# A change to a kernel

A Trainium2 kernel in Tile. Each change is traced through the code before it is run; then its result is given, and at the end why.

## The inputs

From the reference program:

~~~python
kernel_name = 'mk_sandwich_d1_jaxref_r4_19b08c'
~~~

The reference program's inputs, by name, type and shape:

~~~text
L0_attn_x: float32 [1, 2048, 512]
L0_attn_Wq: float32 [512, 512]
L0_attn_Wk: float32 [512, 512]
L0_attn_Wv: float32 [512, 512]
L0_attn_Wo: float32 [512, 512]
L0_attn_Wbeta: float32 [512, 16]
L0_attn_ln_w: float32 [16, 32]
L0_attn_ln_b: float32 [16, 32]
L0_attn_Wg1: float32 [512, 32]
L0_attn_Wg2: float32 [32, 512]
L0_attn_norm_w: float32 [512]
L0_ffn_gate_w: float32 [512, 1536]
L0_ffn_up_w: float32 [512, 1536]
L0_ffn_down_w: float32 [1536, 512]
L0_ffn_gate_scale: float32 [1536]
L0_ffn_up_scale: float32 [1536]
L0_ffn_down_scale: float32 [512]
~~~

## The kernel

This version passes the check below. Parts that the changes do not touch are left out, as marked.

~~~python
from contextlib import ExitStack
import numpy as np
import concourse.bass as bass
import concourse.tile as tile
from concourse import mybir
from concourse._compat import with_exitstack
F32 = mybir.dt.float32
F32R = mybir.dt.float32r
I32 = mybir.dt.int32
AF = mybir.ActivationFunctionType
ALU = mybir.AluOpType
AX = mybir.AxisListType
P = 128
T = 2048
D = 512
NH, DH, CH = 16, 32, 16
NF = 12
NB = T // P
NC = P // CH
NHALF = 4
FB = 512
_CONST = [("ident", 128), ("causal", 128), ("bsel", 16)]
_PARAM = [
    ("lw", 64), ("lb", 64), ("lwt", 4), ("lbt", 4), ("nwt", 4), ("gs", NF), ("us", NF), ("ds", D),
]
SW = 33
def _columns(spec):
    at, out = 0, {}
    for name, n in spec:
        out[name] = (at, at + n)
        at += n
    return out, at
def _constants():
    r = np.arange(P)
    v = {}
    v["ident"] = r[:, None] == r[None, :]
    v["causal"] = r[:, None] <= r[None, :]
    v["bsel"] = r[:, None] == 32 + np.arange(NH)[None, :]
    return np.concatenate([np.asarray(v[n], np.float32).reshape(P, w) for n, w in _CONST], axis=1)
HOP, SIDE_HOP, LOAD = 0.12, 0.5, 3.5
HB, TAIL, SKEW = 5, 4, 2
R_W = 1.0
R_PRE, R_SCO, R_POST = 0.0, 0.2, 1.4
class Event:
    def __init__(self):
        self.at = None
    def set(self, at):
        self.at = at
class Slots:
    def __init__(self, n):
        self.free = [0.0] * n
    def put(self, at):
        self.free.append(at)
class Sched:
    SLACK = {"PE": 0.3, "DVE": 0.3, "ACT": 0.35, "POOL": 0.0, "SP": 0.0}
    def __init__(self):
        self.engine = {"PE": 0.0, "DVE": 0.0, "ACT": 0.0, "POOL": 0.0, "SP": 0.0}
        self.tasks = []
        self.table = None
        self.now = 0.0
    def add(self, gen, rank, chain=False):
        task = dict(gen=gen, rank=rank, ready=self.now, last=None, chain=chain, need=None)
        self.tasks.append(task)
        self._advance(task, None)
    def _advance(self, task, value):
        try:
            task["req"] = task["gen"].send(value)
        except StopIteration:
            self.tasks.remove(task)
    def _settle(self):
        again = True
        while again:
            again = False
            for task in sorted(self.tasks, key=lambda t: t["rank"]):
                kind = task["req"][0]
                if kind == "wait" and task["req"][1].at is not None:
                    task["ready"] = max(task["ready"], task["req"][1].at)
                    task["last"] = None
# ... lines 79 to 88 left out
                elif kind == "take" and len(task["req"][1].free) >= task["req"][2]:
# ... lines 90 to 94 left out
                    again = True
    def _us(self, task):
        us, table = task["req"][2], task["req"][5]
        return us + (1.28 if table not in (None, self.table) else 0.0)
    def _start(self, task):
        eng = task["req"][1]
        hop = 0.0 if task["last"] in (None, eng) else HOP if task["chain"] else SIDE_HOP
        return max(self.engine[eng], task["ready"] + hop)
    def run(self):
        while True:
# ... lines 105 to 117 left out
            for eng in self.engine:
                mine = [(self._start(t), t) for t in ops if t["req"][1] == eng]
                fit = [
                    (s, t) for s, t in mine
                    if t["chain"] or eng not in need or s + self._us(t) <= need[eng] + self.SLACK[eng]
                ]
                if not fit:
                    continue
                first = min(s for s, _ in fit)
                s, t = min(((s, t) for s, t in fit if s <= first + 1e-9), key=lambda x: x[1]["rank"])
                if best is None or s < best[0]:
# ... lines 129 to 133 left out
            self.now = max(self.now, s)
            t["ready"] = s + dur + t["req"][4]
            t["last"] = eng
            self._advance(t, t["ready"])
def op(eng, us, need=None, late=0.0, table=None):
    return ("op", eng, us, need, late, table)
# ... lines 140 to 156 left out
):
    nc = tc.nc
    PSUM = bass.MemoryType.PSUM
    tt, ts, stt = nc.vector.tensor_tensor, nc.vector.tensor_scalar, nc.vector.scalar_tensor_tensor
    gtt, act, dma = nc.gpsimd.tensor_tensor, nc.scalar.activation, nc.sync.dma_start
    const = ctx.enter_context(tc.tile_pool(name="const", bufs=1))
    small = ctx.enter_context(tc.tile_pool(name="small", bufs=4))
    dram = ctx.enter_context(tc.tile_pool(name="dram", bufs=1, space=bass.MemoryType.DRAM))
    def rsqrt_parts(src, shape, scale, eps, pool, tag):
        yield op("DVE", 0.6)
        xs = pool.tile(shape, F32, tag=tag + "x", name=tag + "x")
        ts(xs, src, scale, eps, ALU.mult, ALU.add)
        yi = pool.tile(shape, I32, tag=tag + "i", name=tag + "i")
        ts(yi, xs.bitcast(I32), 1, None, ALU.logical_shift_right)
        ts(yi, yi, -1.0, 1597463007.0, ALU.mult, ALU.add)
        y = yi.bitcast(F32)
        for n in range(3):
            yield op("DVE", 0.6)
            t = pool.tile(shape, F32, tag=tag + "t", name=tag + "t")
            tt(t, xs, y, ALU.mult)
            stt(t, t, -0.5, y, ALU.mult, ALU.mult)
            z = pool.tile(shape, F32, tag=tag + f"y{n % 2}", name=tag + f"y{n}")
            stt(z, t, 1.5, y, ALU.add, ALU.mult)
            y = z
        return y
    eps5 = const.tile([P, 1], F32, tag="eps5", name="eps5")
    nc.vector.memset(eps5, 1e-5)
    eps6 = const.tile([P, 1], F32, tag="eps6", name="eps6")
    nc.vector.memset(eps6, 1e-6)
    xa = const.tile([P, NB, D], F32, tag="xa", name="xa")
# ... lines 187 to 191 left out
    cs = const.tile([P, cn], F32, tag="cs", name="cs")
    nc.scalar.dma_start(cs, cst)
    ps = const.tile([P, pn], F32, tag="ps", name="ps")
    nc.gpsimd.dma_start(ps, prm)
    def C(name):
        return cs[:, ccol[name][0] : ccol[name][1]]
    def V(name):
        return ps[:, pcol[name][0] : pcol[name][1]]
    ident, causal, bsel = C("ident"), C("causal"), C("bsel")
    nwt, gsc, usc, dsc = V("nwt"), V("gs"), V("us"), V("ds")
    w8d = [dram.tile([P, 3, D], F32, tag=f"w8d{f}", name=f"w8d{f}") for f in range(NF)]
    EARLY = 4
    keep = ctx.enter_context(tc.tile_pool(name="keep", bufs=1))
    p_gen = ctx.enter_context(tc.tile_pool(name="p_gen", bufs=5, space=PSUM))
    w8 = [keep.tile([P, 3, D], F32R, tag=f"w8_{f}", name=f"w8_{f}") if 3 <= f < EARLY else None for f in range(NF)]
    with ExitStack() as st1:
        st_p = ExitStack()
        w1 = st1.enter_context(tc.tile_pool(name="w1", bufs=1))
        b2 = st1.enter_context(tc.tile_pool(name="b2", bufs=2))
        b1 = st1.enter_context(tc.tile_pool(name="b1", bufs=1))
        sc = st1.enter_context(tc.tile_pool(name="sc", bufs=2))
        state = st1.enter_context(tc.tile_pool(name="state", bufs=3))
        p_kh = st_p.enter_context(tc.tile_pool(name="p_kh", bufs=1, space=PSUM))
        p_up = st_p.enter_context(tc.tile_pool(name="p_up", bufs=1, space=PSUM))
        def load_w(src, name, pool=keep):
            t = pool.tile([P, 4, D], F32, tag=name, name=name)
            dma(t, src.rearrange("(k p) n -> p k n", p=P))
            return t
        wk_s = load_w(wk, "wk_s")
        wv_s = load_w(wv, "wv_s")
        wgb_s = w1.tile([P, 4, 64], F32, tag="wgb_s", name="wgb_s")
        nc.scalar.dma_start(wgb_s, wgb[:, 0:64].rearrange("(k p) n -> p k n", p=P))
        wg2_s = w1.tile([64, D], F32, tag="wg2_s", name="wg2_s")
# ... lines 225 to 230 left out
        lwb = w1.tile([P, D], F32, tag="lwb", name="lwb")
        lbb = w1.tile([P, D], F32, tag="lbb", name="lbb")
# ... lines 233 to 239 left out
        kbs, krs, rows, zs = [], [], [], []
        lw3 = V("lw").rearrange("p (r e) -> p r e", r=2)
        for n in range(2):
            t = keep.tile([P, NC, 4, 64], F32, tag=f"kb{n}", name=f"kb{n}")
            nc.gpsimd.memset(t, 0.0)
            kbs.append(t)
            t = keep.tile([P, NHALF, 2, P], F32, tag=f"kr{n}", name=f"kr{n}")
            nc.gpsimd.memset(t, 0.0)
            krs.append(t)
            t = w1.tile([P, NHALF, 2, 8, SW], F32, tag=f"row{n}", name=f"row{n}")
            nc.vector.memset(t, 0.0)
            nc.vector.memset(t[:, :, :, 6, DH], 1e-6)
            for i in range(NHALF):
                nc.vector.memset(t[:, i, :, 0, :], 1.0 / DH)
                tt(t[:, i, :, 1, 0:DH], lw3, lw3, ALU.mult)
            rows.append(t)
            t = w1.tile([P, NHALF, 6, 2], F32, tag=f"z{n}", name=f"z{n}")
            nc.vector.memset(t, -float(DH))
            zs.append(t)
        nums = p_kh.tile([P, D], F32, tag="kh", name="kh")
        kh = nums[:, 0 : 2 * DH].rearrange("p (r e) -> p r e", r=2)
        ups = p_up.tile([P, 2, D], F32, tag="up", name="up")
        up = ups[:, :, 0 : 2 * DH]
        sched = Sched()
        gen, tables = Slots(5), Slots(1)
        ready = [Event() for _ in range(NB)]
        half_in = [Event() for _ in range(2 * NB)]
        half_out = [Event() for _ in range(2 * NB)]
        begun = [Event() for _ in range(NB)]
        vb_out = [Event() for _ in range(NB)]
        at_in = [Event() for _ in range(NB)]
        at_out = [Event() for _ in range(NB)]
        done = [Event() for _ in range(NB)]
        chain_end = Event()
        rounded = [Event() for _ in range(NF)]
        made = [Event() for _ in range(NB)]
        front = [Event() for _ in range(NB)]
        kr_in = [Event() for _ in range(2 * NB)]
        data = [{n: Event() for n in ("last_ot", "stored", "scored", "beta", "qt_in")} for _ in range(NB)]
        kc_d = [dram.tile([P, D], F32, tag=f"kc_d{n}", name=f"kc_d{n}") for n in range(2)]
        tg_d = [dram.tile([P, NH, SW], F32, tag=f"tg_d{n}", name=f"tg_d{n}") for n in range(2)]
        vb_d = [dram.tile([P, D], F32, tag=f"vb_d{n}", name=f"vb_d{n}") for n in range(2)]
        heads = [P, NH, DH]
        def by_head(ap):
            return ap.rearrange("p (h e) -> p h e", e=DH)
        def over(ap):
            return ap.unsqueeze(2).to_broadcast(heads)
        def head_rsqrt(src, scale, tag, newton=False):
            yield op("ACT", 0.65)
            sq = b2.tile([P, D], F32, tag="sq", name="sq")
            act(sq, src, AF.Square)
            yield op("DVE", 0.73)
            ss = small.tile([P, NH], F32, tag=tag + "s", name="ss")
            nc.vector.tensor_reduce(ss, by_head(sq), AX.X, ALU.add)
            if newton:
                return (yield from rsqrt_parts(ss, [P, NH], scale, 1e-6, small, tag + "n"))
            yield ("take", tables, 1)
            end = yield op("ACT", 0.3, table="sqrt")
            z = small.tile([P, NH], F32, tag=tag + "z", name="z")
            act(z, ss, AF.Sqrt, bias=eps6, scale=scale)
            tables.put(end)
            yield op("DVE", 0.28)
            r = small.tile([P, NH], F32, tag=tag + "r", name="r")
            nc.vector.reciprocal(r, z)
            return r
        def norm_row(src, tag, newton=False):
            yield op("DVE", 0.73)
            st = small.tile([P, 6], F32, tag=tag + "st", name="st")
            nc.vector.bn_stats(st, src)
            yield op("DVE", 0.18)
            mv = small.tile([P, 2], F32, tag=tag + "mv", name="mv")
            nc.vector.bn_aggr(mv, st)
            if newton:
                r = yield from rsqrt_parts(mv[:, 1:2], [P, 1], 1.0, 1e-5, small, tag + "n")
            else:
                yield ("take", tables, 1)
                end = yield op("ACT", 0.3, table="sqrt")
                z = small.tile([P, 1], F32, tag=tag + "z", name="z")
                act(z, mv[:, 1:2], AF.Sqrt, bias=eps5)
                tables.put(end)
                yield op("DVE", 0.4)
                r = small.tile([P, 1], F32, tag=tag + "r", name="r")
                nc.vector.reciprocal(r, z)
            nb = small.tile([P, 1], F32, tag=tag + "nb", name="nb")
            stt(nb, mv[:, 0:1], -1.0, r, ALU.mult, ALU.mult)
            return r, nb
        def turned(src, dst):
            yield ("take", gen, 1)
            yield op("PE", 0.6)
            pt = p_gen.tile([P, 4, P], F32, tag="gen", name="pt")
            for k in range(4):
                nc.tensor.transpose(pt[:, k, :], src[:, k * P : (k + 1) * P], ident)
            if dst is not None:
                end = yield op("ACT", 0.65)
                nc.scalar.copy(dst, pt)
                gen.put(end)
            return pt
        def product(lhs, rhs, name):
            yield ("take", gen, 1)
            pp = None
            for k in range(4):
                yield op("PE", 1.0)
                if pp is None:
                    pp = p_gen.tile([P, D], F32, tag="gen", name=name)
                nc.tensor.matmul(pp, lhsT=lhs[:, k, :], rhs=rhs[:, k, :], start=(k == 0), stop=(k == 3))
            return pp
        def pre(b):
            d = data[b]
            if b >= 2:
                yield ("wait", front[b - 2])
            r, nb = yield from norm_row(xa[:, b, :], "x")
            if b >= 1:
                yield ("wait", front[b - 1])
# ... lines 353 to 355 left out
            xn = b1.tile([P, D], F32, tag="xn", name="xn")
            act(xn, xa[:, b, :], AF.Identity, bias=nb, scale=r)
            xt = b2.tile([P, 4, P], F32, tag="xt", name="xt")
            yield from turned(xn, xt)
            d["xt"] = xt
            got_k = Event()
            sched.add(pre_sig(b, xt), rank=b + R_PRE + 0.1)
            sched.add(pre_v(b, xt, got_k), rank=b + R_PRE + 0.05)
            pk = yield from product(xt, wk_s, "pk")
            end = yield op("ACT", 0.65)
            kn = b2.tile([P, D], F32, tag="kn", name="kn")
# ... lines 367 to 379 left out
            if b >= 2:
                yield ("wait", begun[b - 1])
                yield ("wait", at_in[b - 2])
            pt = yield from turned(kn, None)
            yield op("ACT", 0.65)
            kt = b2.tile([P, 4, P], F32, tag="kt", name="kt")
            nc.scalar.copy(kt, pt)
            d["kt"] = kt
            for h in range(4):
                end = yield op("ACT", 0.6)
                sl = slice(32 * h, 32 * h + 32)
                nc.scalar.copy(
                    kbs[b % 2][sl, :, :, h * CH : (h + 1) * CH].rearrange("p n g c -> p g n c"),
                    pt[sl].rearrange("p g (n c) -> p g n c", c=CH),
                )
            gen.put(end)
            ready[b].set(end)
            yield ("wait", d["stored"])
            yield ("wait", d["scored"])
            made[b].set(end)
        def load_kr(b, half, stored):
            yield ("wait", stored)
            if b == 0 and half == 1:
                yield ("wait", data[b]["stored"])
            n = 2 * b + half
            if n >= 2:
                yield ("wait", half_out[n - 2])
            src = kc_d[b % 2].rearrange("(c n i) (r q e) -> q n c (i r) e", c=CH, n=2, r=2, q=8)
            dst = krs[n % 2].rearrange("p i r k -> p (i r) k")
            for q in range(8):
                t = yield op("SP", 0.6)
                sl, at = slice(CH * q, CH * q + CH), 32 * (q % 4)
                dma(dst[sl, :, at : at + DH], src[q, half])
            kr_in[n].set(t + LOAD)
        def pre_v(b, xt, got_k):
            d = data[b]
            pv = yield from product(xt, wv_s, "pv")
            if b:
                yield ("wait", data[b - 1]["stored"])
            end = yield op("ACT", 0.65)
            u = b1.tile([P, D], F32, tag="u", name="u")
# ... lines 421 to 430 left out
            m = small.tile([P, NH], F32, tag="tm", name="tm")
# ... lines 432 to 435 left out
            tg = b1.tile([P, NH, SW], F32, tag="tg", name="tg")
# ... lines 437 to 445 left out
            for half in range(2):
                sched.add(load_rows(b, half), rank=b + R_PRE - 1)
        def load_rows(b, half):
            n = 2 * b + half
            if n >= 2:
                yield ("wait", half_out[n - 2])
            row = rows[n % 2]
            t = yield op("SP", 0.6)
            src = tg_d[b % 2].rearrange("(n c i) (r q) e -> n q (c i r) e", c=CH, n=2, r=2)
            dma(row.rearrange("p i r s e -> p (i r) s e")[:, :, 2, :], src[half])
            yield ("at", t + LOAD)
            t = yield op("ACT", 0.25)
            nc.scalar.copy(zs[n % 2][:, :, 4, :], row[:, :, :, 2, DH])
            half_in[n].set(t)
        def pre_sig(b, xt):
# ... lines 461 to 463 left out
            for k in range(4):
                yield op("PE", 0.28)
                if pg is None:
                    pg = p_gen.tile([P, P], F32, tag="gen", name="pg")
                nc.tensor.matmul(pg[0:64, :], lhsT=wgb_s[:, k, :], rhs=xt[:, k, :], start=(k == 0), stop=(k == 3))
            end = yield op("ACT", 0.3)
            gb = b1.tile([64, P], F32, tag="gb", name="gb")
            nc.scalar.copy(gb, pg[0:64, :])
            gen.put(end)
            if b >= 1:
                yield ("wait", data[b - 1]["scored"])
            if b >= 3:
                yield ("wait", done[b - 3])
            yield ("take", gen, 3)
            yield op("PE", 0.28)
            pb = p_gen.tile([P, NH], F32, tag="gen", name="pb")
            nc.tensor.matmul(pb, lhsT=gb, rhs=bsel[0:64, :], start=True, stop=True)
            yield op("PE", 1.0)
            pgt = p_gen.tile([P, D], F32, tag="gen", name="pgt")
            nc.tensor.matmul(pgt, lhsT=gb, rhs=wg2_s, start=True, stop=True)
            pq = None
            for k in range(4):
                yield op("PE", 1.0)
                if pq is None:
                    pq = p_gen.tile([P, D], F32, tag="gen", name="pq")
                nc.tensor.matmul(pq, lhsT=xt[:, k, :], rhs=wq_s[:, k, :], start=(k == 0), stop=(k == 3))
            front[b].set(sched.now)
            sb = b2.tile([P, NH], F32, tag="sb", name="sb")
            sg = b2.tile([P, D], F32, tag="sg", name="sg", bufs=3)
            sq = b1.tile([P, D], F32, tag="sgq", name="sgq")
            yield ("take", tables, 1)
            yield ("rank", -5)
            yield op("ACT", 0.65, table="sig")
            act(sg, pgt, AF.Sigmoid)
            end = yield op("ACT", 0.3, table="sig")
            act(sb, pb, AF.Sigmoid)
            gen.put(end)
            gen.put(end)
            end = yield op("ACT", 0.65 + 1.5, table="sig")
            act(sq, pq, AF.Sigmoid)
            end -= 1.5
            act(small.tile([P, 1], F32, tag="back", name="back"), eps6, AF.Sqrt)
# ... lines 506 to 511 left out
            q = b2.tile([P, D], F32, tag="q", name="q", bufs=3)
            tt(q, pq, sq, ALU.mult)
            gen.put(end)
            qt = b2.tile([P, 4, P], F32, tag="qt", name="qt", bufs=3)
# ... lines 516 to 522 left out
        def scores(b):
            d = data[b]
            yield ("wait", ready[b])
            yield ("wait", d["qt_in"])
            if b:
                yield ("wait", at_out[b - 1])
            at = b1.tile([P, NH, P], F32, tag="at", name="at")
            yield ("take", gen, 4)
            pa = []
            for g in range(4):
                yield op("PE", 0.5)
                for h in range(4):
                    sl = slice(32 * h, 32 * h + 32)
                    if g == 0:
                        pa.append(p_gen.tile([P, 4, P], F32, tag="gen", name="pa"))
# ... lines 538 to 547 left out
        def mask(b, view, h):
            t = yield op("POOL", 1.35)
            gtt(view, view, causal.unsqueeze(1).to_broadcast([P, 4, P]), ALU.mult)
            if h == 3:
                at_in[b].set(t)
        def post(b):
# ... lines 554 to 561 left out
            vbt = b1.tile([P, D], F32, tag="vbt", name="vbt")
# ... lines 563 to 565 left out
            for g in range(4):
                yield op("PE", 0.4)
                if qh is None:
                    qh = p_gen.tile([P, 4, P], F32, tag="gen", name="qh")
# ... lines 570 to 584 left out
            oh = b2.tile([P, 4, P], F32, tag="oh", name="oh", bufs=1)
            nc.scalar.copy(oh, qh)
            gen.put(end)
            pt = yield from turned(oh.rearrange("p g t -> p (g t)"), None)
            pt = pt.rearrange("p g e -> p (g e)")
            r = yield from head_rsqrt(pt, 1.0 / DH, "q", b == NB - 1)
            end = yield op("DVE", 0.75)
            o = b2.tile([P, D], F32, tag="o", name="o")
            tt(by_head(o), by_head(pt), over(r), ALU.mult)
            gen.put(end)
            yield op("POOL", 1.35)
            gtt(o, o, lwb, ALU.mult)
            yield op("POOL", 1.35)
# ... lines 598 to 605 left out
            ot = b1.tile([P, 4, P], F32, tag="ot", name="ot")
            yield from turned(o, ot)
            po = yield from product(ot, wo_s, "po")
            if b + 1 < NB:
                data[b + 1]["last_ot"].set(0.0)
            r, nb = yield from norm_row(po, "y", b == NB - 1)
            if b:
                yield ("wait", done[b - 1])
            end = yield op("ACT", 0.65)
            y = b1.tile([P, D], F32, tag="y", name="y")
# ... lines 616 to 618 left out
            gtt(xa[:, b, :], xa[:, b, :], y, ALU.add)
            done[b].set(end)
        steps = [
            ("PE", 0.45), ("DVE", 0.4), ("DVE", 0.33), ("DVE", 0.47), ("ACT", 0.28, "sqrt"),
            ("DVE", 0.2), ("DVE", 0.2), ("DVE", 0.2), ("ACT", 0.8),
            ("DVE", 0.2), ("DVE", 0.2), ("DVE", 0.2), ("DVE", 0.33), ("DVE", 0.26), ("DVE", 0.23),
            ("PE", 0.66), ("DVE", 0.31),
        ]
        def chain_ops():
            out = []
            for n, (eng, us, *table) in enumerate(steps):
                need, t, last = {}, (0.0 if eng == "ACT" else us), eng
                for m in range(1, len(steps) + 1):
                    e, u, *_ = steps[(n + m) % len(steps)]
                    if e != last:
                        t += HOP
                    need.setdefault(e, t)
                    if not (e == "ACT"):
                        t += u
                    last = e
                need.pop(eng, None)
                out.append(op(eng, us, need, table=table[0] if table else None))
            return out
        def chain():
            ops = chain_ops()
            S = state.tile([P, 4, DH], F32, tag="S0", name="S0")
            nc.vector.memset(S, 0.0)
            full = [P, 2, DH]
            for b in range(NB):
                yield ("wait", ready[b])
                if b >= 2:
                    yield ("wait", at_out[b - 2])
                for i in range(NC):
                    n, ii = 2 * b + i // NHALF, i % NHALF
                    kb, kr, row, z = kbs[b % 2], krs[n % 2], rows[n % 2][:, ii], zs[n % 2][:, ii]
                    step = iter(ops)
                    t = yield next(step)
                    if i == 0:
                        begun[b].set(t)
                        data[b]["S"] = S
                    for g in range(4):
                        half = slice(64 * (g % 2), 64 * (g % 2) + 64)
                        nc.tensor.matmul(kh[half, g // 2, :], lhsT=kb[:, i, g, :], rhs=S[:, g, :], start=True, stop=True)
                    if ii == 0:
                        yield ("wait", half_in[n])
                    yield next(step)
                    tt(
                        row[:, :, 3:6, 0:DH], kh.unsqueeze(2).to_broadcast([P, 2, 3, DH]), row[:, :, 0:3, 0:DH],
                        ALU.mult,
                    )
                    yield next(step)
                    tt(
                        row[:, :, 6:8, 0:DH], kh.unsqueeze(2).to_broadcast([P, 2, 2, DH]), row[:, :, 3:5, 0:DH],
                        ALU.mult,
                    )
                    t0 = yield next(step)
                    nc.vector.tensor_reduce(z[:, 0:4, :].rearrange("p s r -> p r s"), row[:, :, 4:8, :], AX.X, ALU.add)
                    t1 = yield next(step)
                    sk = small.tile([P, 2, 2], F32, tag="sk", name="sk")
                    act(sk[:, 0, :], z[:, 2, :], AF.Sqrt)
                    yield ("at", t0)
                    yield next(step)
                    iv, y = nums[:, 64:66], nums[:, 66:74].rearrange("p (s r) -> p s r", r=2)
                    nc.vector.reciprocal(iv, z[:, 2, :])
                    yield next(step)
                    tt(y, z[:, 1:5, :], iv.unsqueeze(1).to_broadcast([P, 4, 2]), ALU.mult)
                    t2 = yield next(step)
                    k1 = small.tile([P, 2, 2], F32, tag="k1", name="k1")
# ... lines 687 to 693 left out
                    k2 = small.tile([P, 2], F32, tag="k2", name="k2")
                    tt(k2, y[:, 0, :], sk[:, 0, :], ALU.mult)
                    yield next(step)
                    stt(sk[:, 1, :], y[:, 2, :], -1.0, k2, ALU.mult, ALU.subtract)
                    yield next(step)
                    kk = nums[:, 74:78].rearrange("p (s r) -> p s r", r=2)
                    tt(kk, sk, y[:, 3:4, :].to_broadcast([P, 2, 2]), ALU.mult)
                    t4 = yield next(step)
                    m = sc.tile([P, 2, 2, DH], F32, tag="m", name="m")
                    tt(
                        m, row[:, :, 2:4, 0:DH],
                        kk.rearrange("p s r -> p r s").unsqueeze(3).to_broadcast([P, 2, 2, DH]), ALU.mult,
                    )
                    yield ("at", max(t3 + HOP, t4))
                    yield next(step)
                    tt(u, m[:, :, 0, :], u, ALU.add)
                    yield next(step)
                    vb = sc.tile([P, 2, DH], F32, tag="vb", name="vb", bufs=3)
                    tt(vb, m[:, :, 1, :], u, ALU.add)
                    sched.add(give(b, i, vb), rank=-4)
                    if ii == 0:
                        yield ("wait", kr_in[n])
                    t = yield next(step)
                    for r in range(2):
                        for j in range(2):
                            half = slice(64 * j, 64 * j + 64)
                            nc.tensor.matmul(
                                up[:, j, r * DH : r * DH + DH], lhsT=kr[half, ii, r, :], rhs=vb[half, r, :],
                                start=True, stop=True,
                            )
                    if ii == NHALF - 1:
                        half_out[n].set(t)
                    yield next(step)
                    S2 = state.tile([P, 4, DH], F32, tag="S0" if i == NC - 1 else "S", name="S")
                    tt(
                        S2.rearrange("p (r j) e -> p r j e", r=2), S.rearrange("p (r j) e -> p r j e", r=2),
                        up.rearrange("p j (r e) -> p r j e", r=2), ALU.add,
                    )
                    S = S2
            st_p.close()
            more["p_gu"] = ctx.enter_context(tc.tile_pool(name="p_gu", bufs=3, space=PSUM))
            chain_end.set(sched.engine["DVE"])
        def give(b, i, vb):
            yield op("SP", 0.6, late=2.5)
            dst = vb_d[b % 2].rearrange("(n c) (r q e) -> n q c r e", c=CH, r=2, q=8)
            dma(dst[i], vb)
            if i == NC - 1:
                vb_out[b].set(sched.engine["SP"] + LOAD - 1.0)
        rawp = st1.enter_context(tc.tile_pool(name="raw", bufs=2))
        rnd = st1.enter_context(tc.tile_pool(name="rnd", bufs=2))
        def weights():
            yield ("wait", begun[0])
            for f in range(NF):
                cols = slice(f * P, (f + 1) * P)
                yield ("rank", 1.3 * f + R_W)
                for part in range(3):
                    yield op("SP", 0.5, late=LOAD + 1.0)
                    raw = rawp.tile([P, D], F32, tag="raw", name=f"raw{f}_{part}")
# ... lines 752 to 757 left out
                    m = rnd.tile([P, D], F32, tag="m", name="m")
# ... lines 759 to 771 left out
                    w = rnd.tile([P, D], F32R, tag="w", name="w", bufs=1)
# ... lines 773 to 776 left out
        NT, NX = FB // P, T // FB
        more = {}
        YB = 5
# ... lines 780 to 785 left out
        def ffn_load(f):
            yield ("wait", rounded[f])
            if f < 3:
                for ev in (ready[NB - 1], front[NB - 1], data[NB - 1]["stored"]):
                    yield ("wait", ev)
                t = keep.tile([P, 4, D], F32R, tag=("wk_s", "wv_s", "wq_s")[f], name=f"w8_{f}")
                w8[f] = t[:, 0:3, :]
            elif f >= EARLY:
                w8[f] = more["w8p"].tile([P, 3, D], F32R, tag=f"w8_{f}", name=f"w8_{f}")
            end = yield op("SP", 0.6, late=LOAD + 1.0)
            dma(w8[f].bitcast(F32), w8d[f])
            w_in[f].set(end)
        def ffn_pre(tb):
# ... lines 799 to 804 left out
            st = small.tile([P, NT, 6], F32, tag="st2", name="st2", bufs=2)
            mv = small.tile([P, NT, 2], F32, tag="mv2", name="mv2", bufs=2)
# ... lines 807 to 811 left out
            if tb % 2 == 0:
                xh = keep.tile([P, 4, FB], F32R, tag="kb0", name=f"xh_{tb}")
                xl = keep.tile([P, 4, FB], F32R, tag="kb1", name=f"xl_{tb}")
            else:
                xh = more["fb"].tile([P, 4, FB], F32R, tag="xh", name=f"xh_{tb}")
                xl = more["fb"].tile([P, 4, FB], F32R, tag="xl", name=f"xl_{tb}")
            xs[tb] = (xh, xl)
            for s in range(NT):
                yield op("DVE", 0.57)
                xn = more["tmp"].tile([P, D], F32, tag="xn", name="xn2")
# ... lines 822 to 824 left out
                pt = p_gen.tile([P, 4, P], F32, tag="gen", name="pt2")
# ... lines 826 to 834 left out
        def ffn(tb, lo, hi):
            yield ("wait", x_in[tb])
            xh, xl = xs[tb]
            for f in range(lo, hi):
                yield ("wait", w_in[f])
                w, both = w8[f], []
                for half in range(2):
                    yield ("take", gus, 1)
                    pp = None
                    for k in range(4):
                        end = yield op("PE", 0.46)
                        if pp is None:
                            pp = more["p_gu"].tile([P, FB], F32, tag="gu", name="gu")
# ... lines 848 to 866 left out
        def ffn_down(tb, slices):
            if slices[0] == 0:
                yield ("take", gen, NT)
                accs[tb] = [p_gen.tile([P, D], F32, tag="gen", name=f"acc{tb}_{s}") for s in range(NT)]
# ... lines 871 to 886 left out
        def ffn_h(tb, f, pg, pu):
# ... lines 888 to 890 left out
            sg = more["tmp"].tile([P, FB], F32, tag=more["sg"][f % len(more["sg"])], name="sg")
# ... lines 892 to 902 left out
            h = pool.tile([P, 2, FB], F32R, tag=tags[f % len(tags)], name="h")
# ... lines 904 to 909 left out
        def ffn_out(tb, some):
            last, n = tb == NX - 1, len(some)
            st = more["small"].tile([P, n, 6], F32, tag=f"st3{n}", name="st3")
            mv = more["small"].tile([P, n, 2], F32, tag=f"mv3{n}", name="mv3")
            ys = []
            for i, s in enumerate(some):
                yield ("take", yb, 1)
                end = yield op("DVE", 0.75)
                y = more["ft"].tile([P, D], F32, tag="y", name="y", bufs=YB)
# ... lines 919 to 924 left out
            if last:
                yield ("take", tables, 1)
                end = yield op("ACT", 0.3, table="sqrt")
                z = more["small"].tile([P, n], F32, tag="z3", name="z3")
# ... lines 929 to 931 left out
                r = more["small"].tile([P, n], F32, tag="r3", name="r3")
# ... lines 933 to 935 left out
            nb = more["small"].tile([P, n], F32, tag="nb3", name="nb3")
# ... lines 937 to 963 left out
    more["w8p"] = ctx.enter_context(tc.tile_pool(name="w8", bufs=1))
    more["fb"] = ctx.enter_context(tc.tile_pool(name="fb", bufs=1))
    more["ft"] = more["tmp"] = ctx.enter_context(tc.tile_pool(name="ft", bufs=2))
    more["small"] = ctx.enter_context(tc.tile_pool(name="small2", bufs=4))
    hp = ctx.enter_context(tc.tile_pool(name="hp", bufs=HB))
# ... lines 969 to 978 left out
def kernel(**inputs):
# ... lines 980 to 982 left out
    def rows_jhc(v):
        v = v.reshape(2, 2, 4, 1, DH).transpose(1, 2, 3, 0, 4)
        return np.broadcast_to(v, (2, 4, CH, 2, DH)).reshape(P, 2 * DH)
    def rows_hd(v):
        return v.reshape(4, P).T
# ... lines 988 to 1021 left out
    for name, v in ins.items():
        v = np.ascontiguousarray(v)
        arrays[f"in_{name}_dram"] = v
        args.append(
            nc.dram_tensor(f"in_{name}_dram", v.shape, mybir.dt.from_np(v.dtype), kind="ExternalInput").ap()
        )
    args.append(nc.dram_tensor("out_0_dram", (1, T, D), F32, kind="ExternalOutput").ap())
# ... lines 1029 to 1033 left out
~~~

## The check

Each version is built for the chip and then run in the instruction-level simulator with its race detector on. The run must end, and the outputs must be finite and agree with the reference within bounds. A version can fail by a data race, a semaphore race, a deadlock, NaN or inf, wrong values, a read of memory that it has not written, or a refusal by the build. The simulator fills memory that was never written with NaN and refuses most reads of bytes that still belong to an earlier tile. Tile gives a tile its slot at its first write; tiles of one tag take their slots in the order in which the code first writes them, while other ready work may be reordered; a deadlock over slots is found when the kernel is built. The race detector takes semaphore waits and drains, with what follows from them, as order. Queue order serves between TensorE's matmuls and transposes, except in the row-tile case below; on another engine it does not order a compute instruction's write after an earlier compute instruction's read, whatever the distance. It also counts as data races, when nothing orders them, two engines on one PSUM bank and 32-partition quadrant, reads included; two matmuls from different row tiles of one tiling mode into one bank and quadrant; and two Pool instructions in which different Q7 cores both read or both write the same 16 partitions, the cores being counted from each operand's start partition. A wait on an engine's compute instruction covers its earlier compute instructions. Most reads of SBUF or PSUM bytes last written under another tensor's name are refused, padding included.

## Change 1, to the kernel above

~~~diff
--- before.py
+++ after.py
@@ -40,7 +40,8 @@
 HOP, SIDE_HOP, LOAD = 0.12, 0.5, 3.5
 HB, TAIL, SKEW = 5, 4, 2
 R_W = 1.0
-R_PRE, R_SCO, R_POST = 0.0, 0.2, 1.4
+OVER = 3.0
+R_PRE, R_SCO, R_POST = 0.0, 0.2, 1.9
 class Event:
     def __init__(self):
         self.at = None
@@ -119,7 +120,7 @@
                 mine = [(self._start(t), t) for t in ops if t["req"][1] == eng]
                 fit = [
                     (s, t) for s, t in mine
-                    if t["chain"] or eng not in need or s + self._us(t) <= need[eng] + self.SLACK[eng]
+                    if t["chain"] or eng not in need or s + self._us(t) <= need[eng] + self.SLACK[eng] + t["req"][6]
                 ]
                 if not fit:
                     continue
@@ -135,8 +136,8 @@
             t["ready"] = s + dur + t["req"][4]
             t["last"] = eng
             self._advance(t, t["ready"])
-def op(eng, us, need=None, late=0.0, table=None):
-    return ("op", eng, us, need, late, table)
+def op(eng, us, need=None, late=0.0, table=None, over=0.0):
+    return ("op", eng, us, need, late, table, over)
 @with_exitstack
 def kernel_body(
     ctx: ExitStack,
@@ -256,12 +257,15 @@
             t = w1.tile([P, NHALF, 6, 2], F32, tag=f"z{n}", name=f"z{n}")
             nc.vector.memset(t, -float(DH))
             zs.append(t)
+        grams = [None, None]
         nums = p_kh.tile([P, D], F32, tag="kh", name="kh")
         kh = nums[:, 0 : 2 * DH].rearrange("p (r e) -> p r e", r=2)
+        iv, y = nums[:, 64:66], nums[:, 66:74].rearrange("p (s r) -> p s r", r=2)
+        kk = nums[:, 74:78].rearrange("p (s r) -> p s r", r=2)
         ups = p_up.tile([P, 2, D], F32, tag="up", name="up")
         up = ups[:, :, 0 : 2 * DH]
         sched = Sched()
-        gen, tables = Slots(5), Slots(1)
+        gen, tables, sqs, os_ = Slots(5), Slots(1), Slots(1), Slots(1)
         ready = [Event() for _ in range(NB)]
         half_in = [Event() for _ in range(2 * NB)]
         half_out = [Event() for _ in range(2 * NB)]
@@ -274,6 +278,9 @@
         rounded = [Event() for _ in range(NF)]
         made = [Event() for _ in range(NB)]
         front = [Event() for _ in range(NB)]
+        gram_in = [Event() for _ in range(2 * NB)]
+        gram_out = [Event() for _ in range(2 * NB)]
+        turned_x = [Event() for _ in range(NB)]
         kr_in = [Event() for _ in range(2 * NB)]
         data = [{n: Event() for n in ("last_ot", "stored", "scored", "beta", "qt_in")} for _ in range(NB)]
         kc_d = [dram.tile([P, D], F32, tag=f"kc_d{n}", name=f"kc_d{n}") for n in range(2)]
@@ -285,12 +292,14 @@
         def over(ap):
             return ap.unsqueeze(2).to_broadcast(heads)
         def head_rsqrt(src, scale, tag, newton=False):
+            yield ("take", sqs, 1)
             yield op("ACT", 0.65)
-            sq = b2.tile([P, D], F32, tag="sq", name="sq")
+            sq = b1.tile([P, D], F32, tag="sq", name="sq")
             act(sq, src, AF.Square)
-            yield op("DVE", 0.73)
+            end = yield op("DVE", 0.73)
             ss = small.tile([P, NH], F32, tag=tag + "s", name="ss")
             nc.vector.tensor_reduce(ss, by_head(sq), AX.X, ALU.add)
+            sqs.put(end)
             if newton:
                 return (yield from rsqrt_parts(ss, [P, NH], scale, 1e-6, small, tag + "n"))
             yield ("take", tables, 1)
@@ -338,7 +347,7 @@
             yield ("take", gen, 1)
             pp = None
             for k in range(4):
-                yield op("PE", 1.0)
+                yield op("PE", 0.88)
                 if pp is None:
                     pp = p_gen.tile([P, D], F32, tag="gen", name=name)
                 nc.tensor.matmul(pp, lhsT=lhs[:, k, :], rhs=rhs[:, k, :], start=(k == 0), stop=(k == 3))
@@ -349,7 +358,7 @@
                 yield ("wait", front[b - 2])
             r, nb = yield from norm_row(xa[:, b, :], "x")
             if b >= 1:
-                yield ("wait", front[b - 1])
+                yield ("wait", turned_x[b - 1])
             if b >= 2:
                 yield ("wait", made[b - 2])
             yield op("ACT", 0.65)
@@ -357,6 +366,7 @@
             act(xn, xa[:, b, :], AF.Identity, bias=nb, scale=r)
             xt = b2.tile([P, 4, P], F32, tag="xt", name="xt")
             yield from turned(xn, xt)
+            turned_x[b].set(0.0)
             d["xt"] = xt
             got_k = Event()
             sched.add(pre_sig(b, xt), rank=b + R_PRE + 0.1)
@@ -381,22 +391,50 @@
                 yield ("wait", begun[b - 1])
                 yield ("wait", at_in[b - 2])
             pt = yield from turned(kn, None)
-            yield op("ACT", 0.65)
+            end = yield op("ACT", 0.65)
             kt = b2.tile([P, 4, P], F32, tag="kt", name="kt")
             nc.scalar.copy(kt, pt)
+            gen.put(end)
             d["kt"] = kt
             for h in range(4):
-                end = yield op("ACT", 0.6)
+                end = yield op("POOL", 0.75)
                 sl = slice(32 * h, 32 * h + 32)
-                nc.scalar.copy(
+                nc.gpsimd.tensor_copy(
                     kbs[b % 2][sl, :, :, h * CH : (h + 1) * CH].rearrange("p n g c -> p g n c"),
-                    pt[sl].rearrange("p g (n c) -> p g n c", c=CH),
+                    kt[sl].rearrange("p g (n c) -> p g n c", c=CH),
                 )
-            gen.put(end)
             ready[b].set(end)
+            for half in range(2):
+                sched.add(gram(b, half), rank=b + R_PRE - 1)
             yield ("wait", d["stored"])
             yield ("wait", d["scored"])
             made[b].set(end)
+        def gram(b, half):
+            n = 2 * b + half
+            if n >= 2:
+                yield ("wait", gram_out[n - 2])
+            yield ("take", gen, 1)
+            pr = None
+            for i in range(NHALF * half, NHALF * half + NHALF):
+                if b == 0 and i == 0:
+                    continue
+                yield op("PE", 0.45)
+                if pr is None:
+                    pr = p_gen.tile([P, NHALF, 2, 64], F32, tag="gen", name="pr")
+                last = kbs[b % 2][:, i - 1] if i else kbs[(b - 1) % 2][:, NC - 1]
+                for g in range(4):
+                    at = slice(64 * (g % 2), 64 * (g % 2) + 64)
+                    nc.tensor.matmul(
+                        pr[at, i % NHALF, g // 2, :], lhsT=last[:, g, :], rhs=kbs[b % 2][:, i, g, :],
+                        start=True, stop=True,
+                    )
+            end = yield op("ACT", 0.65)
+            first = 1 if n == 0 else 0
+            t = b2.tile([P, NHALF, 2, 64], F32, tag="gram", name="gram")
+            nc.scalar.copy(t[:, first:], pr[:, first:])
+            gen.put(end)
+            grams[n % 2] = t
+            gram_in[n].set(end)
         def load_kr(b, half, stored):
             yield ("wait", stored)
             if b == 0 and half == 1:
@@ -466,6 +504,8 @@
                 if pg is None:
                     pg = p_gen.tile([P, P], F32, tag="gen", name="pg")
                 nc.tensor.matmul(pg[0:64, :], lhsT=wgb_s[:, k, :], rhs=xt[:, k, :], start=(k == 0), stop=(k == 3))
+            if b >= 1:
+                yield ("wait", front[b - 1])
             end = yield op("ACT", 0.3)
             gb = b1.tile([64, P], F32, tag="gb", name="gb")
             nc.scalar.copy(gb, pg[0:64, :])
@@ -478,12 +518,12 @@
             yield op("PE", 0.28)
             pb = p_gen.tile([P, NH], F32, tag="gen", name="pb")
             nc.tensor.matmul(pb, lhsT=gb, rhs=bsel[0:64, :], start=True, stop=True)
-            yield op("PE", 1.0)
+            yield op("PE", 0.88)
             pgt = p_gen.tile([P, D], F32, tag="gen", name="pgt")
             nc.tensor.matmul(pgt, lhsT=gb, rhs=wg2_s, start=True, stop=True)
             pq = None
             for k in range(4):
-                yield op("PE", 1.0)
+                yield op("PE", 0.88)
                 if pq is None:
                     pq = p_gen.tile([P, D], F32, tag="gen", name="pq")
                 nc.tensor.matmul(pq, lhsT=xt[:, k, :], rhs=wq_s[:, k, :], start=(k == 0), stop=(k == 3))
@@ -493,13 +533,13 @@
             sq = b1.tile([P, D], F32, tag="sgq", name="sgq")
             yield ("take", tables, 1)
             yield ("rank", -5)
-            yield op("ACT", 0.65, table="sig")
+            yield op("ACT", 0.65, table="sig", over=OVER)
             act(sg, pgt, AF.Sigmoid)
-            end = yield op("ACT", 0.3, table="sig")
+            end = yield op("ACT", 0.3, table="sig", over=OVER)
             act(sb, pb, AF.Sigmoid)
             gen.put(end)
             gen.put(end)
-            end = yield op("ACT", 0.65 + 1.5, table="sig")
+            end = yield op("ACT", 0.65 + 1.5, table="sig", over=OVER)
             act(sq, pq, AF.Sigmoid)
             end -= 1.5
             act(small.tile([P, 1], F32, tag="back", name="back"), eps6, AF.Sqrt)
@@ -588,8 +628,9 @@
             pt = yield from turned(oh.rearrange("p g t -> p (g t)"), None)
             pt = pt.rearrange("p g e -> p (g e)")
             r = yield from head_rsqrt(pt, 1.0 / DH, "q", b == NB - 1)
+            yield ("take", os_, 1)
             end = yield op("DVE", 0.75)
-            o = b2.tile([P, D], F32, tag="o", name="o")
+            o = b1.tile([P, D], F32, tag="o", name="o")
             tt(by_head(o), by_head(pt), over(r), ALU.mult)
             gen.put(end)
             yield op("POOL", 1.35)
@@ -605,6 +646,7 @@
                 yield ("wait", d["last_ot"])
             ot = b1.tile([P, 4, P], F32, tag="ot", name="ot")
             yield from turned(o, ot)
+            os_.put(0.0)
             po = yield from product(ot, wo_s, "po")
             if b + 1 < NB:
                 data[b + 1]["last_ot"].set(0.0)
@@ -619,58 +661,70 @@
             gtt(xa[:, b, :], xa[:, b, :], y, ALU.add)
             done[b].set(end)
         steps = [
-            ("PE", 0.45), ("DVE", 0.4), ("DVE", 0.33), ("DVE", 0.47), ("ACT", 0.28, "sqrt"),
-            ("DVE", 0.2), ("DVE", 0.2), ("DVE", 0.2), ("ACT", 0.8),
-            ("DVE", 0.2), ("DVE", 0.2), ("DVE", 0.2), ("DVE", 0.33), ("DVE", 0.26), ("DVE", 0.23),
-            ("PE", 0.66), ("DVE", 0.31),
+            ("DVE", 0.4, 0.0), ("DVE", 0.33, 0.4), ("ACT", 0.3, 0.45), ("DVE", 0.47, 0.73), ("ACT", 0.28, 1.32),
+            ("DVE", 0.2, 1.2), ("DVE", 0.2, 1.4), ("DVE", 0.2, 1.6), ("ACT", 0.8, 1.92),
+            ("DVE", 0.2, 1.8), ("DVE", 0.2, 2.0), ("DVE", 0.2, 2.2), ("DVE", 0.33, 2.4), ("PE", 0.45, 2.8),
+            ("DVE", 0.26, 2.84), ("DVE", 0.23, 3.1), ("PE", 0.3, 3.45), ("PE", 0.55, 3.75),
         ]
+        period = 3.87
         def chain_ops():
             out = []
-            for n, (eng, us, *table) in enumerate(steps):
-                need, t, last = {}, (0.0 if eng == "ACT" else us), eng
+            for n, (eng, us, at) in enumerate(steps):
+                need = {}
                 for m in range(1, len(steps) + 1):
-                    e, u, *_ = steps[(n + m) % len(steps)]
-                    if e != last:
-                        t += HOP
-                    need.setdefault(e, t)
-                    if not (e == "ACT"):
-                        t += u
-                    last = e
+                    e, _, start = steps[(n + m) % len(steps)]
+                    need.setdefault(e, start - at + (period if n + m >= len(steps) else 0.0))
                 need.pop(eng, None)
-                out.append(op(eng, us, need, table=table[0] if table else None))
+                out.append(op(eng, us, need, table="sqrt" if (eng, us) == ("ACT", 0.28) else None))
             return out
+        def k_S(b, i, S, stop):
+            for g in range(4):
+                half = slice(64 * (g % 2), 64 * (g % 2) + 64)
+                nc.tensor.matmul(
+                    kh[half, g // 2, :], lhsT=kbs[b % 2][:, i, g, :], rhs=S[:, g, :], start=(g < 2), stop=stop and g > 1,
+                )
         def chain():
             ops = chain_ops()
             S = state.tile([P, 4, DH], F32, tag="S0", name="S0")
             nc.vector.memset(S, 0.0)
-            full = [P, 2, DH]
+            yield ("wait", ready[0])
+            t_kh = yield op("PE", 0.45)
+            k_S(0, 0, S, True)
+            t_up = 0.0
             for b in range(NB):
-                yield ("wait", ready[b])
                 if b >= 2:
                     yield ("wait", at_out[b - 2])
                 for i in range(NC):
                     n, ii = 2 * b + i // NHALF, i % NHALF
-                    kb, kr, row, z = kbs[b % 2], krs[n % 2], rows[n % 2][:, ii], zs[n % 2][:, ii]
+                    end = b == NB - 1 and i == NC - 1
+                    kr, row, z = krs[n % 2], rows[n % 2][:, ii], zs[n % 2][:, ii]
                     step = iter(ops)
-                    t = yield next(step)
-                    if i == 0:
-                        begun[b].set(t)
-                        data[b]["S"] = S
-                    for g in range(4):
-                        half = slice(64 * (g % 2), 64 * (g % 2) + 64)
-                        nc.tensor.matmul(kh[half, g // 2, :], lhsT=kb[:, i, g, :], rhs=S[:, g, :], start=True, stop=True)
                     if ii == 0:
                         yield ("wait", half_in[n])
+                    if i == 0:
+                        begun[b].set(t_kh)
+                    yield ("at", t_kh + HOP)
                     yield next(step)
                     tt(
                         row[:, :, 3:6, 0:DH], kh.unsqueeze(2).to_broadcast([P, 2, 3, DH]), row[:, :, 0:3, 0:DH],
                         ALU.mult,
                     )
-                    yield next(step)
+                    t0 = yield next(step)
                     tt(
                         row[:, :, 6:8, 0:DH], kh.unsqueeze(2).to_broadcast([P, 2, 2, DH]), row[:, :, 3:5, 0:DH],
                         ALU.mult,
                     )
+                    op_S = next(step)
+                    if b or i:
+                        yield ("at", t_up + HOP)
+                        yield op_S
+                        S = state.tile([P, 4, DH], F32, tag="S" if i else "S0", name="S")
+                        nc.scalar.copy(
+                            S.rearrange("p (r j) e -> p r j e", r=2), up.rearrange("p j (r e) -> p r j e", r=2),
+                        )
+                    if i == 0:
+                        data[b]["S"] = S
+                    yield ("at", t0)
                     t0 = yield next(step)
                     nc.vector.tensor_reduce(z[:, 0:4, :].rearrange("p s r -> p r s"), row[:, :, 4:8, :], AX.X, ALU.add)
                     t1 = yield next(step)
@@ -678,7 +732,6 @@
                     act(sk[:, 0, :], z[:, 2, :], AF.Sqrt)
                     yield ("at", t0)
                     yield next(step)
-                    iv, y = nums[:, 64:66], nums[:, 66:74].rearrange("p (s r) -> p s r", r=2)
                     nc.vector.reciprocal(iv, z[:, 2, :])
                     yield next(step)
                     tt(y, z[:, 1:5, :], iv.unsqueeze(1).to_broadcast([P, 4, 2]), ALU.mult)
@@ -696,7 +749,6 @@
                     yield next(step)
                     stt(sk[:, 1, :], y[:, 2, :], -1.0, k2, ALU.mult, ALU.subtract)
                     yield next(step)
-                    kk = nums[:, 74:78].rearrange("p (s r) -> p s r", r=2)
                     tt(kk, sk, y[:, 3:4, :].to_broadcast([P, 2, 2]), ALU.mult)
                     t4 = yield next(step)
                     m = sc.tile([P, 2, 2, DH], F32, tag="m", name="m")
@@ -704,32 +756,46 @@
                         m, row[:, :, 2:4, 0:DH],
                         kk.rearrange("p s r -> p r s").unsqueeze(3).to_broadcast([P, 2, 2, DH]), ALU.mult,
                     )
+                    op_K = next(step)
+                    if not end:
+                        nb, ni = (b, i + 1) if i + 1 < NC else (b + 1, 0)
+                        n2 = 2 * nb + ni // NHALF
+                        yield ("wait", ready[nb])
+                        yield ("wait", gram_in[n2])
+                        yield op_K
+                        k_S(nb, ni, S, False)
                     yield ("at", max(t3 + HOP, t4))
                     yield next(step)
                     tt(u, m[:, :, 0, :], u, ALU.add)
-                    yield next(step)
+                    t5 = yield next(step)
                     vb = sc.tile([P, 2, DH], F32, tag="vb", name="vb", bufs=3)
                     tt(vb, m[:, :, 1, :], u, ALU.add)
                     sched.add(give(b, i, vb), rank=-4)
+                    if end:
+                        break
+                    t_kh = yield next(step)
+                    for r in range(2):
+                        for j in range(2):
+                            half = slice(64 * j, 64 * j + 64)
+                            nc.tensor.matmul(
+                                kh[half, r, :], lhsT=grams[n2 % 2][half, ni % NHALF, r, :], rhs=vb[half, r, :],
+                                start=False, stop=(r == 1),
+                            )
+                    if ni % NHALF == NHALF - 1:
+                        gram_out[n2].set(t_kh)
                     if ii == 0:
                         yield ("wait", kr_in[n])
-                    t = yield next(step)
+                    t_up = yield next(step)
                     for r in range(2):
                         for j in range(2):
                             half = slice(64 * j, 64 * j + 64)
                             nc.tensor.matmul(
                                 up[:, j, r * DH : r * DH + DH], lhsT=kr[half, ii, r, :], rhs=vb[half, r, :],
-                                start=True, stop=True,
+                                start=(b == 0 and i == 0 and r == 0), stop=(r == 1),
+                                skip_group_check=True,
                             )
                     if ii == NHALF - 1:
-                        half_out[n].set(t)
-                    yield next(step)
-                    S2 = state.tile([P, 4, DH], F32, tag="S0" if i == NC - 1 else "S", name="S")
-                    tt(
-                        S2.rearrange("p (r j) e -> p r j e", r=2), S.rearrange("p (r j) e -> p r j e", r=2),
-                        up.rearrange("p j (r e) -> p r j e", r=2), ALU.add,
-                    )
-                    S = S2
+                        half_out[n].set(t_up)
             st_p.close()
             more["p_gu"] = ctx.enter_context(tc.tile_pool(name="p_gu", bufs=3, space=PSUM))
             chain_end.set(sched.engine["DVE"])
~~~

### Trace

1. Hunks.
- Constants, `Sched.run`, `op`: R_POST becomes 1.9, OVER is added, and each request gets a seventh field.
- Set-up: `grams`, hoisted views `iv`, `y`, `kk` of the `nums` bank, Slots `sqs` and `os_`, events `gram_in`, `gram_out`, `turned_x`.
- `head_rsqrt`: `sq` moves from b2 to b1. `post`: `o` moves from b2 to b1 under `os_`.
- `product`, `pre_sig`: PE costs, a moved wait on `front[b - 1]`, and `over=OVER`.
- `pre`: four copies into `kbs` move from ACT (reading PSUM `pt`) to Pool (reading SBUF `kt`); `gram` tasks are spawned.
- `gram`: tag "gen" in PSUM, and b2 tag "gram".
- `steps`, `chain_ops`, `k_S`, `chain`: kh is split into k·S plus gram·vb; S accumulates in `up` and ACT copies it out.

2. Scheduler fields. Is `t["req"][6]` present on every request? `fit` walks `ops`, which are op tuples, and `op` now returns seven fields. The keyword `over` in `op` is a parameter of a module-level function, so it does not meet the local function `over(ap)`. Closed.

3. Hoisted views. `iv` and `y` are no longer assigned in the printed part of `chain`, so they resolve to the enclosing scope. Columns 64:66, 66:74 and 74:78 lie in one 512-column bank and do not overlap kh at 0:64. The other `y` names sit inside nested functions. Closed on the printed lines.

4. Space. `gram` is 4·2·64·4 = 2048 bytes, two slots, 4096. `sq` and `o` each give up one 2048-byte slot. The net change is 0.

5. `sq` and `o` slots. `sqs.put(end)` follows the traced `tensor_reduce`, the only printed reader. `os_.put(0.0)` follows the transposes of `o`. Each next tile is thus first written after the last reader is traced. Could `post(b)` take `os_` before `post(b-1)` and then wait on `last_ot`? Blocks pass the chain one after another with lower rank first; the start of `post` is left out, and no printed line reverses the order.

6. Arithmetic. `gram` gives pr[m, n] = sum over p of last[p, m]·cur[p, n]. With lhsT = gram and rhs = vb the result is sum over m of gram[m, n]·vb[m], which is k(i+1)·k(i)·v(i). Together with k(i+1)·S(i) this is k(i+1)·S(i+1). At trip (0,0) S is zero and `k_S(0, 0, S, True)` alone serves. At (0,1) S is copied from `up` after trip (0,0). At the last trip, b=15, i=7, `break` precedes the matmuls; `op_K` is skipped and nothing later needs kh. Correct.

7. Accumulation bits. In `k_S`, g=0 starts in quadrants 0-1 and clears that bank; g=1 does the same for quadrants 2-3. g=2 and g=3 have start False, find clear bits in columns 32:64 and overwrite. The gram matmuls then find set bits and add. VectorE writes to columns 64:78 leave the bits alone, as the Trainium skill's PSUM page states. For `up`, r=0 of the first trip starts per bank j, r=1 overwrites, and later trips add. Sound.

8. First gram. For n=0, i=0 is skipped, `first` is 1, and both copy and read use indices 1 to 3. `pr` is 512 fp32, one bank. No unwritten read.

9. Waits. At (b,7) the chain waits `ready[b+1]` before giving vb(b,7). `pre(b+1)` needs `begun[b]`, `at_in[b-1]` and `made[b-1]`, hence `at_out[b-2]` and `vb_out[b-2]`, all of earlier blocks. `gram(b+1, 0)` waits `gram_out[2b]`, set at ni=3 of block b. `gram(b+1, 1)` waits `gram_out[2b+1]`, set during i=6. No cycle in the printed lines.

10. `kbs` reuse. `pre(b+1)` overwrites the buffer of b-1 after `begun[b]`, which comes after `gram_in[2b]`, so the cross-block read of chunk 7 is traced first. Closed.

11. Row tiles. Gram matmuls take K = 64 rows at 0 or 64, into partitions 0:64 or 64:128; the two land in different quadrants. `k_S` takes K = 128 into the same quadrants, which is another tiling mode, so the one-mode bank rule does not apply. Queue order between a 128-row tile and the row tile at 64 is less plain; left open.

12. The Pool copies. `nc.gpsimd.tensor_copy` runs on `sl = slice(32 * h, 32 * h + 32)`, starting at partitions 0, 32, 64, 96. Counted from the operand's start, copy h=1 puts core 0 on 32-47 and core 1 on 48-63; h=3 puts cores 0 and 1 on 96-127. The printed neighbours on Pool are full width: `gtt(view, view, ...)`, `gtt(o, o, lwb, ...)`, `gtt(xa[:, b, :], ...)` and the `kbs` memsets. There core 2 serves 32-47 and core 6 serves 96-111. Different cores therefore read and write the same 16 partitions in neighbouring instructions. The old ACT copies had no such split.

13. Is there an order between them? The GPSIMD page of the Trainium skill says consecutive Pool instructions are no barrier between cores; a semaphore wait is needed. The copy waits on the ACT write of `kt`, which follows the transposes of `kn`. An `xa` add of an earlier block is read next by the FFN or not at all in that path, so nothing feeding `kt` reads what it writes. In the other direction, copies write `kbs`, read by `k_S` and `gram`; a following `gtt` on `o` or `view` depends on `qh` or on scores, and scores wait `ready[b]` only in the Python schedule, which is not a semaphore. `view` derives from `kt` and q, not evidently from `kbs`. With 16 blocks of four copies among masks and post multiplies, some pair is probably unordered. Tile tracks data dependencies, and these pairs share no bytes, so no wait follows from tracking. Whether the builder adds one for shifted Pool operands is not shown.

14. Weighing. Arithmetic, bits, space, slots and waits close. The Pool copies at shifted start partitions next to full-width Pool work have no line that orders them; the row-tile mix on kh is a second, weaker doubt of the same kind. The forecast is a data race, with a pass if the builder orders such Pool pairs.

Verdict before the run: it fails with a data race (chance of passing: 42 in 100).

### Result

The version passed the check.

## Why change 1 passed

A near version deadlocked:

~~~text
DeadlockException: Deadlock detected!
Tile gb_1444 (needed by I-1445, InstTensorCopy from kernel.py::509) is waiting for a slot of tag 'gb' (without tag= or offset=, a tile's tag is its name) of pool 'b1' (bufs=1); all of that tag's slots are held by gb_1203.
If the tiles on a line above must be live at the same time, raise bufs= for their tag or give some of them another tag.
  line 1092, in kernel: with tile.TileContext(nc, schedule_with_timeline_sim=True) as tc:
~~~

From that version to this one:

~~~diff
--- before.py
+++ after.py
@@ -505,4 +505,6 @@
                     pg = p_gen.tile([P, P], F32, tag="gen", name="pg")
                 nc.tensor.matmul(pg[0:64, :], lhsT=wgb_s[:, k, :], rhs=xt[:, k, :], start=(k == 0), stop=(k == 3))
+            if b >= 1:
+                yield ("wait", front[b - 1])
             end = yield op("ACT", 0.3)
             gb = b1.tile([64, P], F32, tag="gb", name="gb")
@@ -680,5 +682,5 @@
                 half = slice(64 * (g % 2), 64 * (g % 2) + 64)
                 nc.tensor.matmul(
-                    kh[half, g // 2, :], lhsT=kbs[b % 2][:, i, g, :], rhs=S[:, g, :], start=True, stop=stop,
+                    kh[half, g // 2, :], lhsT=kbs[b % 2][:, i, g, :], rhs=S[:, g, :], start=(g < 2), stop=stop and g > 1,
                 )
         def chain():
@@ -778,5 +780,5 @@
                             nc.tensor.matmul(
                                 kh[half, r, :], lhsT=grams[n2 % 2][half, ni % NHALF, r, :], rhs=vb[half, r, :],
-                                start=False, stop=True,
+                                start=False, stop=(r == 1),
                             )
                     if ni % NHALF == NHALF - 1:
@@ -790,5 +792,6 @@
                             nc.tensor.matmul(
                                 up[:, j, r * DH : r * DH + DH], lhsT=kr[half, ii, r, :], rhs=vb[half, r, :],
-                                start=(b == 0 and i == 0), stop=True,
+                                start=(b == 0 and i == 0 and r == 0), stop=(r == 1),
+                                skip_group_check=True,
                             )
                     if ii == NHALF - 1:
~~~

The easiest place to break is `gb`, tag `gb` of `b1` with one slot. Change 1 lets `pre(b)` go on at `turned_x[b - 1]`, set just after block b-1's transposes, so `pre_sig(b)` can start while `pre_sig(b-1)` sits between its copy into `gb` and its `pb` and `pgt` matmuls. That gap holds long waits, written in `pre_sig(b)` as `data[b - 1]["scored"]`, `done[b - 3]` and a take of three `gen` slots; for block b-1 each index is one lower.

The line that keeps it right is the new `yield ("wait", front[b - 1])` before `gb` is created. `front[b-1]` is set after the `pb`, `pgt` and `pq` matmuls are traced, so both readers of the old `gb` precede the next write in the code.

The near version lacks that wait. Its message says I-1445, an InstTensorCopy, needs a slot for `gb_1444` while `gb_1203` holds the only one: a later copy traced ahead of the holder's readers. Those are likely neighbouring blocks; the message does not name the reader or the full cycle. The rule that tiles of one tag are first written in code order is the check's; the one slot comes from the message. In the earlier kernel `pre` itself waited for `front[b - 1]` before `xn`.

The trace in hindsight. No step traced `gb`. Step 1 noted "a moved wait on `front[b - 1]`" and step 9 closed the waits without it. `b1`, the readers after `done[b - 3]` and the weaker `turned_x` wait were all printed and show both the danger and its cure.

Steps 12 to 14 made the forecast. Counting cores from the start partition is right, and the hazard is real on trn2. The check counts such a pair as a data race even where the two "share no bytes", unless it is ordered. The false step is in 13: from tracking alone it concluded that some pair is "probably unordered", and the passing run shows that none was reported. What orders the pairs is not shown. The `kbs` memsets do share bytes with the copies, but Tile tracks such writes; which wait orders them is not shown.

Step 9's "hence" for `vb_out[b-2]` rests on no printed line. The row-tile doubt of step 11 was not reported in the passing run; that settles nothing for the chip. Steps 4, 6, 7 and 8 recount correctly.

To carry over. When a change relaxes the wait that kept successive blocks apart, check each single-slot tag they share: the old tile's last reader must not have to wait for the next tile's first write or for work behind it; here it is traced first.
